# Two-layer graph attention with sparse neighbour gathers and a dense fallback

A Trainium2 kernel in Tile, and a series of changes to it. Each change is traced through the code, then its result is given.

The kernel numbers the adjacency rows, sorts the nodes by degree into 16 blocks of 128, and treats each block, layer and half of the batch as one unit with up to `SLOTS[t]` neighbours per node. Generators interleave the phases of neighbouring units: `chunk_job` gathers two neighbour slots at a time into a ring of 16 SBUF tiles, `logits0` and `logits1` score them, and `sums0` and `sums1` add them up with identity matmuls in PSUM. `after0` scatters the rows of the second layer's tables `qg`, and `after1` scatters the output. The Python functions `tick` and `pump` decide the order of the code, with `credits`, `ahead`, `tabled` and `scored` as gates. The scheduler derives all semaphore waits and slot waits from that order, except among scatters declared free of each other.

## The inputs

The reference program's inputs, by name, type and shape:

~~~text
x: float32 [8, 2048, 256]
adj: int32 [2048, 2048]
L0_gnn_W1: float32 [256, 256]
L0_gnn_W2: float32 [256, 256]
L0_gnn_W3: float32 [256, 256]
L1_gnn_W: float32 [256, 256]
L1_gnn_a: float32 [128]
~~~

## The kernel

This version passes the check below. Parts that the changes do not touch are left out, as marked.

~~~python
import math
from collections import deque
from contextlib import ExitStack
import concourse.bass as bass
import concourse.tile as tile
from concourse import mybir
from concourse.bass import ts
from concourse.masks import make_identity
from concourse._compat import with_exitstack
F32 = mybir.dt.float32
BF16 = mybir.dt.bfloat16
I32 = mybir.dt.int32
I16 = mybir.dt.int16
I8 = mybir.dt.int8
AF = mybir.ActivationFunctionType
ALU = mybir.AluOpType
AX = mybir.AxisListType
PSUM = bass.MemoryType.PSUM
AT = bass.IndirectOffsetOnAxis
P = 128
ALPHA = 0.2
EPS = 1e-5
H = 4
D = 64
MASKED = -127.0
DOWN = 2.0**-60
UP = 2.0**60
LOWEST = -3.0e38
SLOTS = (38, 24, 23, 21, 20, 19, 19, 18, 17, 17, 16, 15, 15, 14, 13, 12)
CHUNK = 2
RING = 16
LEAD = 5
LATE = 6
FAR = float(2**16)
class Weights:
    def __init__(self, nc, const, tmp, ps_tile, w1, w2, w3, wq, a, C, tag):
        KC = C // P
        self.ident = const.tile([P, P], F32, tag="ident", name=f"{tag}ident")
        make_identity(nc, self.ident)
        self.mhalf = const.tile([P, 1], F32, tag="mhalf", name=f"{tag}mhalf")
        nc.gpsimd.memset(self.mhalf, -0.5)
        self.roots = const.tile([P, 2], F32, tag="roots", name=f"{tag}roots")
        nc.gpsimd.memset(self.roots[:, 0:1], EPS)
        nc.gpsimd.memset(self.roots[:, 1:2], -math.log(2.0) / 3.0)
        self.w3 = const.tile([P, KC, C], F32, tag="w3", name=f"{tag}w3_sb")
        self.wqs = const.tile([P, KC, C + 2 * H], F32, tag="wqs", name=f"{tag}wqs")
        self.A = const.tile([P, KC, C], F32, tag="A", name=f"{tag}A")
        a_bc = const.tile([P, 2 * D], F32, tag="a_bc", name=f"{tag}a_bc")
        w12 = tmp.tile([P, 2, KC, C], F32, tag="t", name=f"{tag}w12")
        for t, src in ((w12[:, 0], w1), (w12[:, 1], w2), (self.w3, w3)):
            nc.scalar.dma_start(t, src.rearrange("(k p) d -> p k d", p=P))
        nc.scalar.dma_start(self.wqs[:, :, :C], wq.rearrange("(k p) d -> p k d", p=P))
        nc.scalar.dma_start(a_bc, a.rearrange("(o d) -> o d", o=1).to_broadcast([P, 2 * D]))
        self.given = w12, a_bc
        self.of = nc, tmp, ps_tile, C, tag
    def products(self):
        nc, tmp, ps_tile, C, tag = self.of
        w12, a_bc = self.given
        KC = C // P
        wT = tmp.tile([P, 2, KC, C], F32, tag="t", name=f"{tag}wT")
# ... lines 61 to 80 left out
        for k in range(KC):
            for j in range(2):
                prod = tmp.tile([P, H, D], F32, tag="t", name=f"{tag}wa_{k}_{j}")
                nc.vector.tensor_tensor(
                    prod,
                    self.wqs[:, k, :C].rearrange("p (h d) -> p h d", h=H),
                    a_bc[:, ts(j, D)].unsqueeze(1).to_broadcast([P, H, D]),
                    ALU.mult,
                )
                nc.vector.tensor_reduce(
                    self.wqs[:, k, C + (1 - j) * H : C + (2 - j) * H], prod, AX.X, ALU.add
                )
    def rows_of(self, nc, const, j, C):
        self.wd = const.tile([P, C // P, P], F32, tag="wd", name="wd")
        nc.gpsimd.memset(self.wd, 0.0)
        for k in range(C // P):
            nc.vector.tensor_copy(
                self.wd[:, k, :].rearrange("p (h r) -> p h r", h=H)[:, :, 0],
                self.wqs[:, k, C + (1 - j) * H : C + (2 - j) * H],
            )
# ... lines 101 to 113 left out
):
    nc = tc.nc
    B, N, C = x.shape
    NT = N // P
    KC = C // P
    HB = B // 2
    HC = HB * C
    HG = HB * H
    HW = HC // 2
    CD = C + H
    QW = 2 * CD
    offs = [sum(SLOTS[:t]) for t in range(NT)]
    total = sum(SLOTS)
    const = ctx.enter_context(tc.tile_pool(name="const", bufs=1))
    ring = ctx.enter_context(tc.tile_pool(name="ring", bufs=RING))
    xop = ctx.enter_context(tc.tile_pool(name="xown", bufs=2))
    xrp = ctx.enter_context(tc.tile_pool(name="xres", bufs=3))
    gp = ctx.enter_context(tc.tile_pool(name="g", bufs=2))
    wp = ctx.enter_context(tc.tile_pool(name="wide", bufs=4))
    qp = ctx.enter_context(tc.tile_pool(name="q", bufs=1))
    hsp = ctx.enter_context(tc.tile_pool(name="hs", bufs=2))
    ep = ctx.enter_context(tc.tile_pool(name="e", bufs=3))
    sp = ctx.enter_context(tc.tile_pool(name="small", bufs=4))
    ps = ctx.enter_context(tc.tile_pool(name="ps", bufs=4, space=PSUM))
    psa = ctx.enter_context(tc.tile_pool(name="psa", bufs=4, space=PSUM))
    def ps_tile(name):
        return ps.tile([P, 512], F32, tag="ps", name=name)
    def acc_tile(name):
        return psa.tile([P, 512], F32, tag="acc", name=name)
    def ring_tile(name):
        return ring.tile([P, CHUNK * 2 * QW], F32, tag="ring", name=name)
    def wide_tile(name):
        return wp.tile([P, 2 * QW], F32, tag="t", name=name)
    def gather(dst, table, index):
        nc.gpsimd.indirect_dma_start(
            out=dst, out_offset=None, in_=table, in_offset=AT(ap=index, axis=0),
            bounds_check=table.shape[0] - 1, oob_is_err=False,
        )
    def scatter(group, table, index, src):
        nc.gpsimd.engine_nop()
        ins = nc.gpsimd.indirect_dma_start(
            out=table, out_offset=AT(ap=index, axis=0), in_=src, in_offset=None
        )
        tc.declare_no_dep(ins.ins, group=group, reason="no row is written twice")
        tc.add_to_no_dep_group(group, ins.ins)
    xg = [tc.dram_tile([N, HC], F32, name=f"xg_{h}") for h in range(2)]
    edges = tc.dram_tile([N, N], F32, name="edges")
    x1s = [tc.dram_tile([N, HC], F32, name=f"x1s_{h}") for h in range(2)]
    qg = [tc.dram_tile([N, 2 * QW], F32, name=f"qg_{h}") for h in range(2)]
    own_d = [tc.dram_tile([N, HG], F32, name=f"own_{h}") for h in range(2)]
    meta_d = tc.dram_tile([N, 8], F32, name="meta_d")
    nc.scalar.preload_act_table_set("natural_log_exp_and_others")
# ... lines 166 to 170 left out
    for it in range(NT):
        r = ring_tile(f"adj_{it}")
        nc.sync.dma_start(r[:, :N].bitcast(I32), adj[ts(it, P), :])
        adjs.append(r)
    count = xrp.tile([P, N], I16, tag="xr", name="count")
    nc.gpsimd.iota(count, pattern=[[1, N]], base=1, channel_multiplier=0)
    ids = const.tile([P, NT], F32, tag="ids", name="ids")
    nc.gpsimd.iota(
        ids, pattern=[[P, NT]], base=0, channel_multiplier=1, allow_small_or_imprecise_dtypes=True
    )
    meta = hsp.tile([P, NT, 8], F32, tag="hs", name="meta")
    nc.gpsimd.memset(meta, 0.0)
    cap = const.tile([P, NT], F32, tag="cap", name="cap")
    for t in range(NT):
        nc.gpsimd.memset(cap[:, t : t + 1], float(SLOTS[t]))
        nc.gpsimd.memset(adjs[t][:, N:], 0.0)
    ones = const.tile([P, P], F32, tag="ones", name="ones")
    nc.gpsimd.memset(ones, 1.0)
    deg = const.tile([P, NT], F32, tag="deg", name="deg")
    junk = hsp.tile([P, N], BF16, tag="hs", name="junk")
    def numbered(v):
        nc.vector.scalar_tensor_tensor(v, v.bitcast(I32), 0.0, count, ALU.is_gt, ALU.mult)
    for it in range(NT):
        v = adjs[it][:, :N]
        numbered(v)
        nc.scalar.activation(junk, v, AF.Sign, accum_out=deg[:, it : it + 1])
        nc.sync.dma_start(edges[ts(it, P), :], v)
        if it == 5:
            for b in range(HB):
                nc.sync.dma_start(xg[0][:, ts(b, C)], x[b])
    key = const.tile([P, NT], F32, tag="key", name="key")
    nc.vector.scalar_tensor_tensor(key, deg, float(N), ids, ALU.mult, ALU.subtract)
    nkey = const.tile([P, NT], F32, tag="nkey", name="nkey")
    nc.vector.tensor_scalar_mul(nkey, key, -1.0)
    spread = ring_tile("spread")[:, :N]
    keys = ring_tile("keys")[:, :N]
    for c in range(NT // 4):
        nc.vector.tensor_tensor(
            spread[:, ts(c, 512)].rearrange("p (t n) -> p t n", t=4),
            ident.unsqueeze(1).to_broadcast([P, 4, P]),
            key[:, ts(c, 4)].unsqueeze(2).to_broadcast([P, 4, P]),
            ALU.mult,
        )
        pk = ps_tile(f"ps_key_{c}")
        nc.tensor.matmul(pk, lhsT=ones, rhs=spread[:, ts(c, 512)], start=True, stop=True)
        nc.scalar.copy(keys[:, ts(c, 512)], pk)
    rank = const.tile([P, NT], F32, tag="rank", name="rank")
    ranki = const.tile([P, NT], I32, tag="ranki", name="ranki")
    sign = const.tile([P, NT // 2], F32, tag="sign", name="sign")
    nc.vector.tensor_copy(meta[:, :, 0], ids)
    nc.vector.tensor_copy(meta[:, :, 1], deg)
    junk1 = ring_tile("junk1")[:, :N]
    for it in range(NT):
# ... lines 224 to 233 left out
        nc.vector.tensor_scalar(
            rank[:, it : it + 1], sign[:, i : i + 1], 0.5, 0.5 * (N - 1), ALU.mult, ALU.add
        )
        nc.vector.tensor_copy(ranki[:, it - 1 : it + 1], rank[:, it - 1 : it + 1])
        for j in (it - 1, it):
            scatter("meta", meta_d[:, :], ranki[:, j : j + 1], meta[:, j, :])
    w.products()
    metas = wide_tile("metas")[:NT, : P * 8]
    nc.scalar.dma_start(metas, meta_d.rearrange("(t p) n -> t (p n)", p=P))
    ranked = const.tile([P, 2, NT], F32, tag="ranked", name="ranked")
# ... lines 244 to 249 left out
    order = const.tile([P, NT], I32, tag="order", name="order")
    nc.vector.tensor_copy(order, ranked[:, 0, :])
    degs = ranked[:, 1, :]
    orderR = const.tile([P, NT, 2], I32, tag="orderR", name="orderR")
    orderP = const.tile([P, NT, 2], I32, tag="orderP", name="orderP")
    half = const.tile([P, NT, 2], F32, tag="half", name="half")
    oidx = const.tile([P, 2, 2, NT, 2], I32, tag="oidx", name="oidx")
    idx = const.tile([P, total], I32, tag="idx", name="idx")
    neg = const.tile([P, total], F32, tag="neg", name="neg")
    nc.vector.tensor_scalar(
        half.rearrange("p t r -> p (t r)"),
        ids[:, 0:1].to_broadcast([P, 2 * NT]), 63.5, None, ALU.is_gt,
    )
    for r in range(2):
# ... lines 264 to 278 left out
    def checks():
        worst = wide_tile("worst")[:, :P]
        nc.gpsimd.memset(worst, 0.0)
        bad = const.tile([P, 2 * NT], F32, tag="bad", name="bad")
        nc.vector.tensor_tensor(bad[:, :NT], degs, cap, ALU.is_gt)
        nc.vector.tensor_scalar(bad[:, NT:], degs, 0.5, None, ALU.is_lt)
        nc.vector.tensor_reduce(worst[:, 0:1], bad, AX.X, ALU.max)
        yield
        pb = ps_tile("ps_bad")
        nc.tensor.transpose(pb[:, :P], worst, ident)
        yield
        most = const.tile([P, 1], F32, tag="most", name="most")
        nc.vector.tensor_reduce(most[0:1, :], pb[0:1, :P], AX.X, ALU.max)
        nc.vector.tensor_copy(flag, most[0:1, :])
        yield
        nc.vector.scalar_tensor_tensor(half, half, 2.0 * N, orderR, ALU.mult, ALU.add)
        for h in range(2):
            for j in range(2):
                nc.vector.tensor_scalar(
                    oidx[:, h, j], half, float((h * HB + j) * N), None, ALU.add
                )
    up = list(range(NT))[::-1]
    def statistics(y, name):
        st = sp.tile([P, HB, nc.vector.BN_STATS_DIM], F32, tag="st", name=f"st_{name}", bufs=2)
        mv = sp.tile([P, HB, nc.vector.BN_AGGR_DIM], F32, tag="mv", name=f"mv_{name}")
        for b in range(HB):
            nc.vector.bn_stats(st[:, b, :], y[:, b, :])
            nc.vector.bn_aggr(mv[:, b, :], st[:, b, :])
            if b % 2 == 1:
                yield
        return mv
    def factors(mv, name):
        rstd = sp.tile([P, HB], F32, tag="rstd", name=f"rstd_{name}")
        z = sp.tile([P, HB], F32, tag="z", name=f"z_{name}", bufs=2)
        nc.scalar.activation(z, mv[:, :, 1], AF.Ln, bias=w.roots[:, 0:1])
        nc.scalar.activation(z, z, AF.Exp, bias=w.roots[:, 1:2], scale=-0.5)
        nc.vector.tensor_tensor(rstd, z, z, ALU.mult)
        nc.vector.scalar_tensor_tensor(rstd, mv[:, :, 1], EPS, rstd, ALU.add, ALU.mult)
        nc.vector.scalar_tensor_tensor(
            rstd, rstd, 3.0 * 2.0 ** (-2.0 / 3.0), z, ALU.subtract, ALU.mult, reverse0=True
        )
        nmr = sp.tile([P, HB], F32, tag="nmr", name=f"nmr_{name}")
        nc.vector.scalar_tensor_tensor(nmr, mv[:, :, 0], -1.0, rstd, ALU.mult, ALU.mult)
        return rstd, nmr
    def normalise(dst, y, b, rstd, nmr):
        nc.scalar.activation(
            dst[:, b, :], y[:, b, :], AF.Identity,
            bias=nmr[:, b : b + 1], scale=rstd[:, b : b + 1],
        )
    def transposed(src, name, dst):
        for i in range(2):
            pt = ps_tile(f"ps_t_{name}_{i}")
            for j in range(4):
                nc.tensor.transpose(pt[:, ts(j, P)], src[:, ts(4 * i + j, P)], ident)
            yield
            nc.scalar.copy(dst[:, ts(i, 512)], pt)
        yield
# ... lines 336 to 350 left out
    class Unit:
        def __init__(self, layer, h, t):
            self.layer, self.h, self.t = layer, h, t
            self.K = SLOTS[t]
            self.name = f"{layer}_{h}_{t}"
            n = self.K if self.K <= RING * CHUNK * 3 // 4 else -(-self.K // 2)
            self.parts = [(k, min(n, self.K - k)) for k in range(0, self.K, n)]
            self.chunks = [[] for _ in self.parts]
            self.p = [None] * len(self.parts)
            self.m, self.s = [], []
            self.ready = False
    scored, tabled = [0], [0]
    evictions = deque()
    late = deque()
    clock = [0]
    credits = [RING]
    jobs = deque()
    def chunk_job(u, i, c):
        k0, K = u.parts[i]
        n = min(CHUNK, K - c * CHUNK)
        r = ring_tile(f"s_{u.name}_{i}_{c}")
        table = (xg, qg)[u.layer][u.h]
        rows = r[:, : CHUNK * table.shape[1]].rearrange("p (s w) -> p s w", s=CHUNK)
        for s in range(n):
            o = offs[u.t] + k0 + c * CHUNK + s
            gather(rows[:, s, :], table[:, :], idx[:, o : o + 1])
        u.chunks[i].append((rows, n, clock[0]))
    def pump():
        while jobs and credits[0] > 0 and jobs[0][0]():
            credits[0] -= 1
            jobs.popleft()[1]()
    listed = [False] * NT
    loaded = {}
    def list_job(t):
        r = ring_tile(f"nb_{t}")[:, :N]
        if t in up[:3]:
            gather(r.bitcast(I32), adj, order[:, t : t + 1])
        else:
            gather(r, edges[:, :], order[:, t : t + 1])
        loaded[t] = r
    def neighbours(t):
        K, o = SLOTS[t], offs[t]
        while t not in loaded:
            yield
        v = loaded[t]
        if t in up[:3]:
            numbered(v)
        rounds = -(-K // 8)
        m = sp.tile([P, 40], F32, tag="m", name=f"m_{t}")
        for i in range(rounds):
            nc.vector.max(m[:, ts(i, 8)], v)
            yield
            if i + 1 < rounds:
                nc.vector.match_replace(v, m[:, ts(i, 8)], v, 0.0)
                yield
        credits[0] += 1
        nc.vector.tensor_scalar(neg[:, o : o + K], m[:, :K], 0.5, LOWEST, ALU.is_lt, ALU.mult)
        far = sp.tile([P, 40], F32, tag="far", name=f"far_{t}", bufs=2)[:, :K]
        nc.vector.tensor_scalar(far, m[:, :K], 0.5, FAR, ALU.is_lt, ALU.mult)
        nc.vector.scalar_tensor_tensor(
            idx[:, o : o + K], m[:, :K], 1.0, far, ALU.subtract, ALU.add
        )
        listed[t] = True
    def before0(u):
        xo = xop.tile([P, HC], F32, tag="xo", name=f"xo_{u.name}")
        gather(xo, xg[u.h][:, :], order[:, u.t : u.t + 1])
        u.xr = xrp.tile([P, 2, HW], F32, tag="xr", name=f"xr_{u.name}")
        for r in range(2):
            for c in range(2):
                nc.sync.dma_start(
                    u.xr[64 * c : 64 * c + 64, r, :], xo[64 * r : 64 * r + 64, ts(c, HW)]
                )
# ... lines 423 to 425 left out
        yield from transposed(xo, f"x_{u.name}", xT)
        while scored[0] < u.index - 1:
            yield
        u.g = gp.tile([P, HC], F32, tag="g", name=f"g_{u.name}")
        yield from projected(
            xT, w.A, f"g_{u.name}", lambda i, pp: nc.scalar.copy(u.g[:, ts(i, 512)], pp)
        )
        u.ready = True
    def logits0(u):
        while not u.ready:
            yield 0
        for i, (k0, K) in enumerate(u.parts):
            n, o = f"{u.name}_{i}", offs[u.t] + k0
            e = ep.tile([P, HB, K], F32, tag="e", name=f"e_{n}")
            for k in range(K):
# ... lines 441 to 446 left out
                for b in range(HB):
                    jt = sp.tile([P, C], BF16, tag="j", name=f"j_{n}_{k}_{b}", bufs=1)
# ... lines 449 to 465 left out
            m = sp.tile([P, HG], F32, tag="m1", name=f"m_{n}")[:, :HB]
# ... lines 467 to 470 left out
            sm = sp.tile([P, HG], F32, tag="s1", name=f"s_{n}")[:, :HB]
# ... lines 472 to 479 left out
    def shares(u, G):
        f = sp.tile([P, 2, HG], F32, tag="f", name=f"f_{u.name}", bufs=1)[:, :, :G]
        top = sp.tile([P, HG], F32, tag="top", name=f"top_{u.name}", bufs=1)[:, :G]
# ... lines 483 to 491 left out
        fs = sp.tile([P, 2, 2, HG // 2], F32, tag="fs", name=f"fs_{u.name}", bufs=1)
# ... lines 493 to 506 left out
        return fs
    def add_slot(u, acc, k, K, rows, s):
        w_ = (C, CD)[u.layer]
        for c in range(2):
            for r in range(2):
                rr = slice(64 * r, 64 * r + 64)
                nc.tensor.matmul(
                    acc[r][64 * c : 64 * c + 64, :],
                    lhsT=ident[rr, rr],
                    rhs=rows[rr, s, c * 2 * w_ : (c + 1) * 2 * w_].rearrange(
                        "p (j w) -> p j w", j=2
                    )[:, :, :C],
                    start=(k == 0),
                    stop=(k == K - 1),
                    tile_position=(64 * r, 64 * c),
                )
    def sums0(u):
        accs = []
        for i, (k0, K) in enumerate(u.parts):
# ... lines 526 to 528 left out
            for k in range(K):
# ... lines 530 to 539 left out
                yield 1
            accs.append(acc)
        def evict():
            u.hs = hsp.tile([P, HC], F32, tag="hs", name=f"hs_{u.name}")
            if len(accs) == 1:
                for r in range(2):
                    nc.scalar.copy(u.hs[:, ts(r, HW)], accs[0][r])
                return
            fs = shares(u, HB)
            for r in range(2):
                for j in range(2):
                    v = u.hs[:, ts(2 * r + j, C)]
                    nc.scalar.activation(
                        v, accs[0][r][:, ts(j, C)], AF.Copy, scale=fs[:, 0, r, j : j + 1]
                    )
                    nc.vector.scalar_tensor_tensor(
                        v, accs[1][r][:, ts(j, C)], fs[:, 1, r, j : j + 1], v, ALU.mult, ALU.add
                    )
        evictions.append(evict)
    def after0(u):
        h, t, n = u.h, u.t, u.name
        while evictions:
            evictions.popleft()()
        hs = u.hs
        hT = wide_tile(f"hT_{n}")
        yield from transposed(hs, f"h_{n}", hT)
        y = wide_tile(f"y0_{n}")[:, :HC]
        def residual(i, pp):
            nc.vector.scalar_tensor_tensor(
                y[:, ts(i, 512)], pp, 0.0, u.xr[:, i, :], ALU.max, ALU.add
            )
# ... lines 571 to 577 left out
        for b in range(HB):
            normalise(yb, yb, b, rstd, nmr)
            if b % 2 == 1:
                yield
        nc.sync.dma_start(x1s[h][ts(t, P), :], y)
        x1T = wide_tile(f"x1T_{n}")
        yield from transposed(y, f"x1_{n}", x1T)
        qrow = qp.tile([P, 2, QW], F32, tag="q", name=f"q_{n}")
        so = sp.tile([P, 2, HG // 2], F32, tag="so", name=f"so_{n}", bufs=2)
        for i in range(HB):
            r, j = divmod(i, 2)
            pq = ps_tile(f"ps_q_{n}_{i}")
            for k in range(KC):
# ... lines 591 to 600 left out
        for c in range(2):
            nc.sync.dma_start(
                own_d[h][ts(t, P), ts(c, HG // 2)].rearrange("(r p) g -> p r g", r=2),
                so[64 * c : 64 * c + 64],
            )
        def store():
            for r in range(2):
                scatter(
                    f"q{h}",
                    qg[h].rearrange("n (q c) -> (n q) c", q=2),
                    orderP[:, t, r : r + 1],
                    qrow[:, r, :],
                )
            tabled[0] += 1
        late.append((clock[0] + 8, store))
    def before1(u):
        h, t = u.h, u.t
        u.own = sp.tile([P, HG], F32, tag="own", name=f"own_{u.name}")
        nc.sync.dma_start(u.own, own_d[h][ts(t, P), :])
        u.ready = True
        yield
    def logits1(u):
        while not u.ready:
            yield 0
        for i, (k0, K) in enumerate(u.parts):
            n, o = f"{u.name}_{i}", offs[u.t] + k0
            wide = [P, K, HG]
            so = u.own.rearrange("p (b g) -> p b g", b=HB)
            e = ep.tile(wide, F32, tag="e", name=f"e_{n}")
            for c in range(-(-K // CHUNK)):
                while len(u.chunks[i]) <= c:
                    yield 0
                while clock[0] < u.chunks[i][c][2] + 5:
                    yield 0
                rows, ns, _ = u.chunks[i][c]
                nc.vector.tensor_tensor(
                    e[:, c * CHUNK : c * CHUNK + ns, :].rearrange("p s (b g) -> p s b g", b=HB),
                    rows[:, :ns, :].rearrange("p s (b w) -> p s b w", b=HB)[:, :, :, C:],
                    so.unsqueeze(1).to_broadcast([P, ns, HB, H]),
                    ALU.add,
                )
                yield ns
            p = e
            nc.vector.scalar_tensor_tensor(p, e, ALPHA, e, ALU.mult, ALU.max)
            nc.vector.tensor_tensor(
                p, p, neg[:, o : o + K].unsqueeze(2).to_broadcast(wide), ALU.add
            )
            yield 0
            m = sp.tile([P, HG], F32, tag="m1", name=f"m1_{n}")
            nc.vector.tensor_reduce(m, p.rearrange("p k c -> p c k"), AX.X, ALU.max)
            nc.vector.tensor_tensor(p, p, m.unsqueeze(1).to_broadcast(wide), ALU.subtract)
            nc.scalar.activation(p, p, AF.Exp)
            yield 0
            yield 0
            pw = ps_tile(f"p_{n}")[:, : K * HG].rearrange("p (k c) -> p k c", k=K)
            sm = sp.tile([P, HG], F32, tag="s1", name=f"s1_{n}")
            nc.vector.tensor_reduce(sm, p.rearrange("p k c -> p c k"), AX.X, ALU.add)
            if len(u.parts) == 1:
                nc.vector.reciprocal(sm, sm)
                nc.vector.tensor_tensor(pw, p, sm.unsqueeze(1).to_broadcast(wide), ALU.mult)
            else:
                nc.vector.tensor_copy(pw, p)
            u.m.append(m)
            u.s.append(sm)
            u.p[i] = pw
            yield 0
    def sums1(u):
        u.xr = xrp.tile([P, 2, HW], F32, tag="xr", name=f"xr_{u.name}")
        nc.sync.dma_start(u.xr.rearrange("p r c -> p (r c)"), x1s[u.h][ts(u.t, P), :])
        while evictions:
            evictions.popleft()()
        u.accs = []
        for i, (k0, K) in enumerate(u.parts):
            while u.p[i] is None:
                yield 0
            acc = [acc_tile(f"acc_{u.name}_{i}_{r}") for r in range(2)]
            for c in range(-(-K // CHUNK)):
                rows, n, _ = u.chunks[i][c]
                v = rows[:, :n, :].rearrange("p s (b w) -> p (s b) w", b=HB)
                v = v[:, :, :C].rearrange("p a (g d) -> p a g d", d=D)
                pv = u.p[i][:, c * CHUNK : c * CHUNK + n, :]
                pv = pv.rearrange("p k (b g) -> p (k b) g", b=HB)
                nc.vector.tensor_tensor(
                    v, v, pv.unsqueeze(3).to_broadcast([P, n * HB, H, D]), ALU.mult
                )
                for s in range(n):
                    add_slot(u, acc, c * CHUNK + s, K, rows, s)
                    if s == n - 1:
                        credits[0] += 1
                    yield 1
            u.accs.append(acc)
    def after1(u):
        h, t, n = u.h, u.t, u.name
        v = u.accs[0]
        if len(u.accs) == 2:
            fs = shares(u, HG)
            v = wide_tile(f"v_{n}")[:, :HC]
            v = [v[:, ts(r, HW)] for r in range(2)]
            v2 = wide_tile(f"v2_{n}")[:, :HC]
            for r in range(2):
                for i, d in ((0, v[r]), (1, v2[:, ts(r, HW)])):
                    nc.vector.tensor_tensor(
                        d.rearrange("p (a d) -> p a d", d=D),
                        u.accs[i][r].rearrange("p (a d) -> p a d", d=D),
                        fs[:, i, r, :].unsqueeze(2).to_broadcast([P, HG // 2, D]),
                        ALU.mult,
                    )
                nc.vector.tensor_tensor(v[r], v[r], v2[:, ts(r, HW)], ALU.add)
            yield
        ex = wide_tile(f"ex_{n}")[:, :HC]
        for r in range(2):
            nc.scalar.activation(ex[:, ts(r, HW)], v[r], AF.Exp)
        nc.scalar.activation(ex, ex, AF.Relu, bias=ones[:, 0:1], scale=-1.0)
        yield
        yield
# ... lines 716 to 725 left out
        def store(o):
            for r in range(2):
                for j in range(2):
                    scatter(
                        "out",
                        out.rearrange("b n c -> (b n) c"),
                        oidx[:, h, j, t, r : r + 1],
                        o[:, 2 * r + j, :],
                    )
        rstd, nmr = factors(mv, n)
        o = wide_tile(f"o_{n}")[:, :HC].rearrange("p (b c) -> p b c", b=HB)
        yield
        for b in range(HB):
            normalise(o, yb, b, rstd, nmr)
            if b % 2 == 1:
                yield
        late.append((clock[0] + LATE, lambda: store(o)))
    units = [Unit(0, h, t) for h in range(2) for t in up]
    mixed = up[:8] + up[15:] + up[8:15]
    units += [Unit(1, 0, t) for t in mixed] + [Unit(1, 1, t) for t in mixed[::-1]]
    for j, u in enumerate(units):
        if j == 0:
            for t in up[:3]:
                jobs.append((lambda: True, lambda t=t: list_job(t)))
        elif j + 2 < NT:
            t = up[j + 2]
            jobs.append((lambda: True, lambda t=t: list_job(t)))
        for i, (k0, K) in enumerate(u.parts):
            for c in range(-(-K // CHUNK)):
                jobs.append(
                    (
                        lambda u=u: listed[u.t] and (u.layer == 0 or tabled[0] >= NT * (u.h + 1)),
                        lambda u=u, i=i, c=c: chunk_job(u, i, c),
                    )
                )
    for j, u in enumerate(units):
        u.index = j
    before = (before0, before1)
# ... lines 764 to 767 left out
    def all_logits():
        for u in units:
            yield from logits[u.layer](u)
            scored[0] += 1
    def finish(u):
        yield from after[u.layer](u)
    stream = all_logits()
    queues = [deque() for _ in range(3)]
    starts, ends, lists = queues
    def tick(limit):
        pump()
        while late and late[0][0] <= clock[0]:
            late.popleft()[1]()
        for _ in range(2):
            if ahead[0] < limit:
                ahead[0] += next(stream, 0)
        for queue in queues:
            for _ in range(min(len(queue), 2)):
                if queue and next(queue[0], queue) is queue:
                    queue.popleft()
        clock[0] += 1
    for t in up[:3]:
        lists.append(neighbours(t))
    for u in units[:3]:
        starts.append(before[u.layer](u))
    ends.append(checks())
    for j, u in enumerate(units):
        begun = False
        if 0 < j and j + 2 < NT:
            lists.append(neighbours(up[j + 2]))
        while len(ends) > 1:
            tick(0)
        if 2 <= j < 10:
            b, half = divmod(j - 2, 2)
            n = ts(half, N // 2)
            nc.sync.dma_start(xg[1][n, ts(b, C)], x[HB + b, n])
        left = float(u.K)
        for share in sums[u.layer](u):
            ahead[0] -= share
            left -= share
            tick(left + units[min(j + 1, len(units) - 1)].K + LEAD)
            if not begun and left <= u.K / 2 and j + 3 < len(units):
                begun = True
                v = units[j + 3]
                starts.append(before[v.layer](v))
        ends.append(finish(u))
    while any(queues) or late:
        tick(0)
@with_exitstack
# ... lines 817 to 827 left out
):
    nc = tc.nc
    B, N, C = x.shape
    NT = N // P
    KC = C // P
    NCH = N // 512
    const = ctx.enter_context(tc.tile_pool(name="gconst", bufs=1))
    maskp = ctx.enter_context(tc.tile_pool(name="gmask", bufs=1))
    xp = ctx.enter_context(tc.tile_pool(name="gxrow", bufs=NT))
    widep = ctx.enter_context(tc.tile_pool(name="gwide", bufs=2 * H))
    valp = ctx.enter_context(tc.tile_pool(name="gval", bufs=1))
    tp = ctx.enter_context(tc.tile_pool(name="gt", bufs=4))
    ptp = ctx.enter_context(tc.tile_pool(name="gpT", bufs=2))
    ep = ctx.enter_context(tc.tile_pool(name="gepi", bufs=2))
    sp = ctx.enter_context(tc.tile_pool(name="gsmall", bufs=8))
    ps = ctx.enter_context(tc.tile_pool(name="gps", bufs=3, space=PSUM))
    psa = ctx.enter_context(tc.tile_pool(name="gpsa", bufs=2, space=PSUM))
    def ps_tile(name):
        return ps.tile([P, 1024], F32, tag="ps", name=name)
    def wide_tile(name):
        return widep.tile([P, N], F32, tag="wide", name=name)
# ... lines 849 to 852 left out
    mask = maskp.tile([P, NT, N], I8, tag="mask", name="gmask")
    for it in range(NT):
        t = tp.tile([P, N], I32, tag="t", name=f"gadj_{it}")
        nc.scalar.dma_start(t, adj[ts(it, P), :])
        nc.vector.tensor_scalar(mask[:, it, :], t, 0.0, MASKED, ALU.is_le, ALU.mult)
    def batch(b):
        xrows = []
        for it in range(NT):
            t = xp.tile([P, C], F32, tag="x", name=f"gx_{it}")
            nc.sync.dma_start(t, x[b, ts(it, P), :])
            xrows.append(t)
        def transpose_rows(dst, name):
            for g in range(NT // 4):
                pt = ps_tile(f"gps_x_{name}_{g}").rearrange("p (k n) -> p k n", k=KC)
                for j in range(4):
                    for k in range(KC):
                        nc.tensor.transpose(
                            pt[:, k, ts(j, P)], xrows[4 * g + j][:, ts(k, P)], ident
                        )
                nc.vector.tensor_copy(dst[0][:, ts(g, 512)], pt[:, 0, :])
                nc.scalar.copy(dst[1][:, ts(g, 512)], pt[:, 1, :])
        def transpose_p(t, name):
            pT = ptp.tile([P, NT, P], F32, tag="pT", name=f"gpT_{name}")
            for half in range(2):
                pt = ps_tile(f"gps_t_{name}_{half}").rearrange("p (j n) -> p j n", n=P)
                for j in range(8):
                    nc.tensor.transpose(pt[:, j, :], t[:, ts(half * 8 + j, P)], ident)
                nc.scalar.copy(pT[:, ts(half, 8), :], pt)
            return pT
        def masked_max(t, it, name):
            mx = sp.tile([P, 1], F32, tag="mx", name=f"gmx_{name}")
# ... lines 884 to 893 left out
            nm = sp.tile([P, 1], F32, tag="nm", name=f"gnm_{name}")
            nc.vector.tensor_scalar_mul(nm, mx, -1.0)
            return nm
        def layernorm(y, dst, name):
            st = sp.tile([P, nc.vector.BN_STATS_DIM], F32, tag="st", name=f"gst_{name}")
            nc.vector.bn_stats(st, y)
            mv = sp.tile([P, nc.vector.BN_AGGR_DIM], F32, tag="mv", name=f"gmv_{name}")
            nc.vector.bn_aggr(mv, st)
            rstd = sp.tile([P, 1], F32, tag="rstd", name=f"grstd_{name}")
            nc.gpsimd.tensor_scalar_add(rstd, mv[:, 1:2], EPS)
            nc.gpsimd.tensor_tensor(rstd, rstd, w.mhalf, ALU.pow)
            nc.vector.tensor_scalar(dst, y, mv[:, 0:1], rstd, ALU.subtract, ALU.mult)
# ... lines 906 to 921 left out
        h3 = valp.tile([P, NT, C], F32, tag="val", name="gh3")
# ... lines 923 to 934 left out
        for it in range(NT):
            t = tp.tile([P, N], F32, tag="t", name=f"gt0_{it}")
# ... lines 937 to 950 left out
            sm = sp.tile([P, 1], F32, tag="sm0", name=f"gsm0_{it}")
            nc.scalar.activation(t, t, AF.Exp, bias=nm, accum_out=sm)
            pT = transpose_p(t, f"0_{it}")
            acc = psa.tile([P, 512], F32, tag="acc", name=f"gacc0_{it}")[:, :C]
# ... lines 955 to 958 left out
            rs = sp.tile([P, 1], F32, tag="rs0", name=f"grs0_{it}")
            nc.vector.reciprocal(rs, sm)
            u = ep.tile([P, C], F32, tag="u", name=f"gu0_{it}")
            nc.scalar.activation(u, acc, AF.Relu, scale=rs)
            y = ep.tile([P, C], F32, tag="y", name=f"gy0_{it}")
# ... lines 964 to 967 left out
        dT = tp.tile([P, N], F32, tag="t", name="gdT")
# ... lines 969 to 980 left out
        q = valp.tile([P, NT, C], F32, tag="val", name="gq")
        s = sp.tile([P, NT, H], F32, tag="s", name="gs", bufs=1)
# ... lines 983 to 1003 left out
        for it in range(NT):
            sm = sp.tile([P, H], F32, tag="sm1", name=f"gsm1_{it}")
            acc = psa.tile([P, 512], F32, tag="acc", name=f"gacc1_{it}")[:, :C]
            for h in range(H):
                t = tp.tile([P, N], F32, tag="t", name=f"gt1_{it}_{h}")
# ... lines 1009 to 1022 left out
            rs = sp.tile([P, H], F32, tag="rs1", name=f"grs1_{it}")
            nc.vector.reciprocal(rs, sm)
            u = ep.tile([P, C], F32, tag="u", name=f"gu1_{it}")
# ... lines 1026 to 1031 left out
            n = ep.tile([P, C], F32, tag="n", name=f"gn_{it}")
            nc.vector.tensor_scalar_min(n, u, 0.0)
            nc.scalar.activation(n, n, AF.Exp)
            y = ep.tile([P, C], F32, tag="y", name=f"gy1_{it}")
# ... lines 1036 to 1053 left out
):
    nc = tc.nc
    flagp = ctx.enter_context(tc.tile_pool(name="flag", bufs=1))
    flag = flagp.tile([1, 1], I32, tag="flag", name="flag")
# ... lines 1058 to 1063 left out
_INS = ["x", "adj", "L0_gnn_W1", "L0_gnn_W2", "L0_gnn_W3", "L1_gnn_W", "L1_gnn_a"]
def kernel(**inputs):
# ... lines 1066 to 1072 left out
    for name in _INS:
        v = _np.ascontiguousarray(inputs[name])
        arrays[f"in_{name}_dram"] = v
        args.append(
            nc.dram_tensor(
# ... lines 1078 to 1081 left out
    args.append(nc.dram_tensor("out_0_dram", shape, F32, kind="ExternalOutput").ap())
# ... lines 1083 to 1087 left out
~~~

## The check

Each version is built for the chip and then run in the instruction-level simulator with its race detector on. The run must end, and the outputs must be finite and agree with the reference within bounds. A version can fail by a data race (a PSUM bank conflict among them), a semaphore race, a deadlock, NaN or inf, wrong values, a read of memory that it has not written, or a refusal by the build. The simulator fills memory that was never written with NaN and refuses most reads of bytes that still belong to an earlier tile. Tile gives a tile its slot at its first write; tiles of one tag take their slots in the order in which the code first writes them, while other ready work may be reordered; a deadlock over slots is found when the kernel is built.

## Change 1, to the kernel above

~~~diff
--- before.py
+++ after.py
@@ -31,6 +31,7 @@
 RING = 16
 LEAD = 5
 LATE = 6
+SHARE = 5
 FAR = float(2**16)
 class Weights:
     def __init__(self, nc, const, tmp, ps_tile, w1, w2, w3, wq, a, C, tag):
@@ -357,6 +358,7 @@
             self.parts = [(k, min(n, self.K - k)) for k in range(0, self.K, n)]
             self.chunks = [[] for _ in self.parts]
             self.p = [None] * len(self.parts)
+            self.ps = [None] * len(self.parts)
             self.m, self.s = [], []
             self.ready = False
     scored, tabled = [0], [0]
@@ -658,11 +660,15 @@
             if len(u.parts) == 1:
                 nc.vector.reciprocal(sm, sm)
                 nc.vector.tensor_tensor(pw, p, sm.unsqueeze(1).to_broadcast(wide), ALU.mult)
+                for k in range((SHARE - 1) * CHUNK, K, SHARE * CHUNK):
+                    own = p[:, k : min(k + CHUNK, K), :]
+                    some = [P, own.shape[1], HG]
+                    nc.vector.tensor_tensor(own, own, sm.unsqueeze(1).to_broadcast(some), ALU.mult)
             else:
                 nc.vector.tensor_copy(pw, p)
             u.m.append(m)
             u.s.append(sm)
-            u.p[i] = pw
+            u.p[i], u.ps[i] = pw, p
             yield 0
     def sums1(u):
         u.xr = xrp.tile([P, 2, HW], F32, tag="xr", name=f"xr_{u.name}")
@@ -674,15 +680,30 @@
             while u.p[i] is None:
                 yield 0
             acc = [acc_tile(f"acc_{u.name}_{i}_{r}") for r in range(2)]
-            for c in range(-(-K // CHUNK)):
+            chunks = -(-K // CHUNK)
+            def weighted(c):
                 rows, n, _ = u.chunks[i][c]
                 v = rows[:, :n, :].rearrange("p s (b w) -> p (s b) w", b=HB)
                 v = v[:, :, :C].rearrange("p a (g d) -> p a g d", d=D)
-                pv = u.p[i][:, c * CHUNK : c * CHUNK + n, :]
+                pv = (u.ps if c % SHARE == SHARE - 1 else u.p)[i]
+                pv = pv[:, c * CHUNK : c * CHUNK + n, :]
                 pv = pv.rearrange("p k (b g) -> p (k b) g", b=HB)
-                nc.vector.tensor_tensor(
-                    v, v, pv.unsqueeze(3).to_broadcast([P, n * HB, H, D]), ALU.mult
-                )
+                if c % SHARE == SHARE - 1:
+                    for a in range(n * HB):
+                        for g in range(H):
+                            nc.scalar.activation(
+                                v[:, a, g, :], v[:, a, g, :], AF.Copy, scale=pv[:, a, g : g + 1]
+                            )
+                else:
+                    nc.vector.tensor_tensor(
+                        v, v, pv.unsqueeze(3).to_broadcast([P, n * HB, H, D]), ALU.mult
+                    )
+            for c in range(chunks):
+                if c % SHARE == 0 and c + SHARE - 1 < chunks:
+                    weighted(c + SHARE - 1)
+                if c % SHARE != SHARE - 1:
+                    weighted(c)
+                rows, n, _ = u.chunks[i][c]
                 for s in range(n):
                     add_slot(u, acc, c * CHUNK + s, K, rows, s)
                     if s == n - 1:
~~~

In `sums1`, every fifth chunk is weighted ahead of its turn by `nc.scalar.activation` with factors from `u.ps`, the SBUF tile `p`, which `logits1` scales for those chunks when a unit has one part. Two things are to be checked: whether each chunk's factors in `u.ps` equal those in `u.p`, and whether three `e` slots suffice, without a cycle, for tiles now read until `sums1`.

`sums1` takes `u.ps` where `c % SHARE == SHARE - 1`: chunks 4 and 9, with first slots 8 and 18. In a one-part unit `logits1` writes `pw` from the unscaled `p`, then multiplies `p` in place by the same `sm` over `range((SHARE - 1) * CHUNK, K, SHARE * CHUNK)`: slots 8 and 18, two each, cut at `K`. In a two-part unit `pw` is a copy of `p`. Both sources carry equal factors.

An `e` tile is now held into the sums of its part. A scored chunk keeps one of 16 credits until its own slots are summed, so scoring leads by at most 32 slots. The limit `left + units[min(j + 1, len(units) - 1)].K + LEAD` stops it early in the second unit ahead, since every unit has at least 12 slots.

One-part units therefore hold three tiles. Around `t = 0`, split 19 and 19, its neighbours have 17 or 18 slots, and a fourth tile needs a lead of at least 20 + 17 = 37. Each fourth first write follows the oldest tile's last read in the code, so every slot wait points backwards.

Verdict: it passes the check.

Result: the version passed the check.

## Change 2, on top of change 1

~~~diff
--- before.py
+++ after.py
@@ -31,6 +31,7 @@
 RING = 16
 LEAD = 5
 LATE = 6
+LEADERS = 6
 SHARE = 5
 FAR = float(2**16)
 class Weights:
@@ -361,7 +362,7 @@
             self.ps = [None] * len(self.parts)
             self.m, self.s = [], []
             self.ready = False
-    scored, tabled = [0], [0]
+    scored, tabled = [0], [0, 0]
     evictions = deque()
     late = deque()
     clock = [0]
@@ -613,7 +614,7 @@
                     orderP[:, t, r : r + 1],
                     qrow[:, r, :],
                 )
-            tabled[0] += 1
+            tabled[h] += 1
         late.append((clock[0] + 8, store))
     def before1(u):
         h, t = u.h, u.t
@@ -761,21 +762,26 @@
             if b % 2 == 1:
                 yield
         late.append((clock[0] + LATE, lambda: store(o)))
-    units = [Unit(0, h, t) for h in range(2) for t in up]
+    units = [Unit(0, 0, t) for t in up[:LEADERS]]
+    for t, v in zip(up, up[LEADERS:]):
+        units += [Unit(0, 1, t), Unit(0, 0, v)]
+    units += [Unit(0, 1, t) for t in up[NT - LEADERS :]]
     mixed = up[:8] + up[15:] + up[8:15]
     units += [Unit(1, 0, t) for t in mixed] + [Unit(1, 1, t) for t in mixed[::-1]]
+    def listing(j):
+        return 0 < j < 2 * NT - 2 and units[j + 2].h == 0
     for j, u in enumerate(units):
         if j == 0:
             for t in up[:3]:
                 jobs.append((lambda: True, lambda t=t: list_job(t)))
-        elif j + 2 < NT:
-            t = up[j + 2]
+        elif listing(j):
+            t = units[j + 2].t
             jobs.append((lambda: True, lambda t=t: list_job(t)))
         for i, (k0, K) in enumerate(u.parts):
             for c in range(-(-K // CHUNK)):
                 jobs.append(
                     (
-                        lambda u=u: listed[u.t] and (u.layer == 0 or tabled[0] >= NT * (u.h + 1)),
+                        lambda u=u: listed[u.t] and (u.layer == 0 or tabled[u.h] >= NT),
                         lambda u=u, i=i, c=c: chunk_job(u, i, c),
                     )
                 )
@@ -814,14 +820,13 @@
     ends.append(checks())
     for j, u in enumerate(units):
         begun = False
-        if 0 < j and j + 2 < NT:
-            lists.append(neighbours(up[j + 2]))
+        if listing(j):
+            lists.append(neighbours(units[j + 2].t))
         while len(ends) > 1:
             tick(0)
-        if 2 <= j < 10:
-            b, half = divmod(j - 2, 2)
-            n = ts(half, N // 2)
-            nc.sync.dma_start(xg[1][n, ts(b, C)], x[HB + b, n])
+        if j < HB:
+            for n in (ts(0, N // 2), ts(1, N // 2)):
+                nc.sync.dma_start(xg[1][n, ts(j, C)], x[HB + j, n])
         left = float(u.K)
         for share in sums[u.layer](u):
             ahead[0] -= share
~~~

The layer-0 units of both halves are interleaved after `LEADERS` units, `tabled` counts per half, `listing` picks the list jobs, and the `xg[1]` copies move to the first `HB` units. Two things are to be checked: whether every copy into `xg[1]` precedes its first gather in code order, and whether `tabled[u.h]` holds back layer-1 gathers until every row of `qg[u.h]` has been scattered.

`LEADERS` is 6 and `HB` is 4. The eight copies stand in iterations 0 to 3, before each loop over `sums`. The first `h = 1` unit is `units[6]`; its `before0` is appended where `j + 3` is 6, inside the share loop of iteration 3. Its chunk jobs stand behind 6 + 7 + 7 + 8 + 8 + 8 = 44 chunks, and 20 chunks of units 0 to 2 plus 16 credits, one per ring slot, allow 36 before iteration 3's copies. Every gather from `xg[1]` follows its copies in the code and waits for them.

`tabled[h] += 1` comes after both scatters of one `store`. Each half has 16 layer-0 units, one per `t`, so `tabled[u.h] >= NT` needs 32 scatters of 128 rows: the 4096 rows of the `(n q) c` view. The group `q{h}` frees scatters only from each other, so a later gather still waits for all of them.

`listing` adds 13 lists to the first three, which makes 16, so every `listed[u.t]` becomes true and the job queue moves on.

Verdict: it passes the check.

Result: the version passed the check.

## Change 3, on top of change 2

~~~diff
--- before.py
+++ after.py
@@ -824,9 +824,10 @@
             lists.append(neighbours(units[j + 2].t))
         while len(ends) > 1:
             tick(0)
-        if j < HB:
-            for n in (ts(0, N // 2), ts(1, N // 2)):
-                nc.sync.dma_start(xg[1][n, ts(j, C)], x[HB + j, n])
+        if 1 <= j <= HB:
+            for half in range(2):
+                n = ts(half, N // 2)
+                nc.sync.dma_start(xg[1][n, ts(j - 1, C)], x[HB + j - 1, n])
         left = float(u.K)
         for share in sums[u.layer](u):
             ahead[0] -= share
~~~

The copies into `xg[1]` are issued at units 1 to `HB` instead of 0 to `HB - 1`, one column block per unit in two row halves. Two things are to be checked: whether the last block's copies precede, in code order, the `xo` gather that `before0` makes for the first `h = 1` unit, and whether they precede the first `chunk_job` gather from `xg[1]`.

`units[6]` is the first unit with `h = 1`. Its `before0` is appended in iteration 3, where `units[3]` has 15 slots, once `left` is 7; seven ticks remain, each advancing the head of `starts` up to twice. The generator ahead of it, for `units[5]`, waits on `while scored[0] < u.index - 1`, which is four scored units. The softmax of `units[3]` needs all its logits before its sums, so that wait has ended and `starts` moves on to `gather(xo, xg[u.h][:, :], order[:, u.t : u.t + 1])`.

Block `j - 1` = 3 is copied only in iteration 4, and even there after the ticks of `while len(ends) > 1:`. A read gets no wait on a write that comes later in the code. The gather thus finds blocks 0 to 2 written and columns 768 to 1023 of its 128 rows not yet written.

The chunk gathers are later: 44 chunks precede them, and the 28 of units 0 to 3 plus 16 credits allow just 44 before these copies. The `xo` gather alone loads unwritten memory, and `transposed` and `projected` would carry it into `u.g`.

Verdict: it produces NaN or inf.

Result: the version produced NaN or inf.

~~~text
NonfiniteError: xg_1_98 has 32768 nan elements, 25% of the runs that the gather moves
~~~

## Change 4, to the kernel above

~~~diff
--- before.py
+++ after.py
@@ -178,8 +178,8 @@
     nc.gpsimd.iota(
         ids, pattern=[[P, NT]], base=0, channel_multiplier=1, allow_small_or_imprecise_dtypes=True
     )
-    meta = hsp.tile([P, NT, 8], F32, tag="hs", name="meta")
-    nc.gpsimd.memset(meta, 0.0)
+    meta = hsp.tile([P, NT, 64], I32, tag="hs", name="meta")
+    nc.gpsimd.memset(meta, 0)
     cap = const.tile([P, NT], F32, tag="cap", name="cap")
     for t in range(NT):
         nc.gpsimd.memset(cap[:, t : t + 1], float(SLOTS[t]))
~~~

The tile `meta` becomes `I32` with 64 columns per block instead of `F32` with 8, and its memset value becomes an integer zero. Two things are to be checked: whether the values of `ids` and `deg` copied into `meta` reach `ranked` in the number format its readers expect, and whether `meta[:, j, :]` agrees in width and dtype with the `meta_d` row that `scatter` writes.

`tensor_copy` converts `ids` and `deg` to integers; both are whole numbers up to 2048 and stay exact. The scatter leaves from `nc.gpsimd`, where the Trainium skill's page "DMA: Bandwidth & Descriptors" places casts between differing dtypes, so `meta_d` receives numbers in F32. The format holds.

`meta_d` is still `[N, 8]`, while `meta[:, j, :]` now has 64 elements. An index r starts at element 8r and runs over rows r to r + 7. `key` is degree times 2048 minus the id. A block holds 128 consecutive ids with at most 38 degrees on the sparse path, so some rows share a degree; two nearest such rows have adjacent keys and ranks r and r + 1. Their runs overlap in 56 elements.

Both writes belong to one DMA, and the same skill page states that no semaphore wait can go between two writes of one DMA and that nothing orders its engines. The reason "no row is written twice" is now false. The zero columns also wipe neighbours' ids and degrees, but that shows only when `metas` is loaded, after the scatters have already raced.

Verdict: it fails with a data race.

Result: the version failed with a data race.

~~~text
RaceCondition: Single-core race (core 0)
WRITE(meta_d_106) without proper synchronization with prior op WRITE(meta_d_106) that updates None to 16, but this WRITE only waited on None >= 0. Both are SDMA packets (numbered per (queue, engine) ring, over the whole run, in the order their producers registered them): prior is packet #1 on SWDGE queue 0 (qPoolDynamic) engine 0; current is packet #0 on SWDGE queue 0 (qPoolDynamic) engine 2: different SDMA engines of one queue, and nothing but a waited semaphore orders packets across engines. Remedy: wait the earlier DMA's semaphore before issuing the later one, or keep every packet of one de [cut]
[cut]
~~~
